# A change to a kernel

A Trainium2 kernel in Tile. Each change is traced through the code before it is run; then its result is given, and at the end why.

## The inputs

The reference program's inputs, by name, type and shape:

~~~text
x: float32 [4, 512, 512]
ctx_2048: float32 [4, 1024, 512]
mask_BxS2_bf1: bool [4, 1024]
L0_attn_wq_comp: float32 [512, 128]
L0_attn_wq_up: float32 [128, 2048]
L0_attn_wk: float32 [512, 128]
L0_attn_wv: float32 [512, 128]
L0_attn_q_norm_w: float32 [128]
L0_attn_k_norm_w: float32 [128]
L0_attn_sink_logit: float32 [16]
L0_attn_out_w1: float32 [4, 512, 512]
L0_attn_out_w2: float32 [2048, 512]
L0_xattn_Wq: float32 [512, 512]
L0_xattn_Wk: float32 [512, 128]
L0_xattn_Wv: float32 [512, 128]
L0_xattn_Wo: float32 [512, 512]
L0_ffn_w_gate: float32 [2048, 512]
L0_ffn_w_up: float32 [2048, 512]
L0_ffn_w_down: float32 [512, 2048]
~~~

## The kernel

This version passes the check below. Lines that stand in the diff are not repeated here, as marked.

~~~python
import math
from contextlib import ExitStack
import numpy as np
import concourse.bass as bass
import concourse.tile as tile
from concourse import mybir
from concourse.bass import ts
# ... lines 8 to 13 stand in the diff
AF = mybir.ActivationFunctionType
ALU = mybir.AluOpType
AX = mybir.AxisListType
PSUM = bass.MemoryType.PSUM
P = 128
B, T, D = 4, 512, 512
NT = B * T // P
QT = T // P
DC = D // P
G = 4
HG = 4
HEADS = G * HG
KEYS = 1024
KT = KEYS // P
DH = 32
FF = 2048
FC = FF // P
LN_EPS = 1e-5
RMS_EPS = 1e-6
Q_EPS = 1e-5
NEG = -1e30
# ... lines 35 to 49 stand in the diff
    const = ctx.enter_context(tc.tile_pool(name="const", bufs=1))
    resid = ctx.enter_context(tc.tile_pool(name="resid", bufs=1))
    small = ctx.enter_context(tc.tile_pool(name="small", bufs=4))
    xres = resid.tile([P, NT, D], F32, name="xres")
    for b in range(B):
        nc.sync.dma_start(
            out=xres[:, b * QT:(b + 1) * QT, :], in_=x[b].rearrange("(t p) d -> p t d", p=P)
        )
    ident = const.tile([P, P], F32, name="ident")
    make_identity(nc, ident)
    neghalf = const.tile([P, QT], F32, name="neghalf")
    nc.gpsimd.memset(neghalf, -0.5)
    def power_neg_half(dst, src):
        nc.gpsimd.tensor_tensor(dst, src, neghalf[:, :src.shape[1]], ALU.pow)
    def layernorm_stats(t0, n):
        stats = small.tile([P, QT, 6], F32, name="stats")
        mv = small.tile([P, QT, 2], F32, name="mv")
        veps = small.tile([P, QT], F32, name="veps")
        rstd = small.tile([P, QT], F32, name="rstd")
        for i in range(n):
            nc.vector.bn_stats(stats[:, i, :], xres[:, t0 + i, :])
            nc.vector.bn_aggr(mv[:, i, :], stats[:, i, :])
        nc.vector.tensor_scalar(veps[:, :n], mv[:, :n, 1], LN_EPS, None, ALU.add)
        power_neg_half(rstd[:, :n], veps[:, :n])
        return mv, rstd
    def normalize(dst, t, i, mv, rstd):
        nc.vector.tensor_scalar(
            dst, xres[:, t, :], mv[:, i, 0:1], rstd[:, i:i + 1], ALU.subtract, ALU.mult
        )
    def transpose_rows(pool, src, dst, tag="tr", copy=None):
        ps = pool.tile([P, DC, P], F32, tag=tag, name="tr_ps")
        for c in range(DC):
            nc.tensor.transpose(ps[:, c, :], src[:, ts(c, P)], ident)
        (copy or nc.scalar.copy)(dst, ps)
    with tc.tile_pool(name="aw", bufs=1) as aw, tc.tile_pool(name="akv", bufs=1) as akv:
        wqc_sb = aw.tile([P, DC, P], F32, name="wqc_sb")
        nc.sync.dma_start(out=wqc_sb, in_=wq_comp.rearrange("(c p) n -> p c n", p=P))
        wkv_sb = aw.tile([P, DC, 2 * P], F32, name="wkv_sb")
        nc.sync.dma_start(out=wkv_sb[:, :, 0:P], in_=wk.rearrange("(c p) n -> p c n", p=P))
        nc.sync.dma_start(out=wkv_sb[:, :, P:2 * P], in_=wv.rearrange("(c p) n -> p c n", p=P))
        cos_sb = aw.tile([P, QT, 64], F32, name="cos_sb")
        nc.sync.dma_start(out=cos_sb, in_=c_cos.rearrange("(t p) n -> p t n", p=P))
        sin_sb = aw.tile([P, QT, 64], F32, name="sin_sb")
        nc.sync.dma_start(out=sin_sb, in_=c_sin.rearrange("(t p) n -> p t n", p=P))
        wqu_sb = aw.tile([P, HEADS * P], F32, name="wqu_sb")
        nc.sync.dma_start(out=wqu_sb, in_=wq_up)
        kw_col = aw.tile([P, 1], F32, name="kw_col")
        nc.sync.dma_start(out=kw_col, in_=k_norm_w.rearrange("(p o) -> p o", o=1))
        qw_col = aw.tile([P, 1], F32, name="qw_col")
        nc.sync.dma_start(out=qw_col, in_=q_norm_w.rearrange("(p o) -> p o", o=1))
        nc.vector.tensor_scalar(qw_col, qw_col, 1.0 / math.sqrt(P), None, ALU.mult)
        sink_sb = aw.tile([P, HEADS], F32, name="sink_sb")
        nc.sync.dma_start(out=sink_sb, in_=sink.partition_broadcast(P))
        nsink_sb = aw.tile([P, HEADS], F32, name="nsink_sb")
        nc.vector.tensor_scalar(nsink_sb, sink_sb, -1.0, None, ALU.mult)
        older = aw.tile([P, P], F32, name="older")
        nc.gpsimd.memset(older, 0.0)
        nc.gpsimd.affine_select(
            out=older, in_=older, compare_op=ALU.is_ge, fill=1.0, base=0,
            pattern=[[-1, P]], channel_multiplier=1,
        )
        older_t = aw.tile([P, P], F32, name="older_t")
        nc.gpsimd.memset(older_t, 1.0)
        nc.gpsimd.affine_select(
            out=older_t, in_=older_t, compare_op=ALU.is_gt, fill=0.0, base=0,
            pattern=[[-1, P]], channel_multiplier=1,
        )
        newer_t = aw.tile([P, P], F32, name="newer_t")
        nc.gpsimd.memset(newer_t, 0.0)
        nc.gpsimd.affine_select(
            out=newer_t, in_=newer_t, compare_op=ALU.is_gt, fill=1.0, base=0,
            pattern=[[-1, P]], channel_multiplier=1,
        )
        neg_sb = aw.tile([P, P], F32, name="neg_sb")
        nc.gpsimd.memset(neg_sb, NEG)
        def heads(ap):
            return ap.unsqueeze(1).to_broadcast([P, HG, P])
        qcT = akv.tile([P, B * T], F32, name="qcT")
        kT = akv.tile([P, B * T], F32, name="kT")
        v_sb = akv.tile([P, NT, P], F32, name="v_sb")
        def rope_norm(work, dst, src, n, qt):
            sq = work.tile([P, n, P], F32, tag=f"sq{n}", name="sq")
            nc.scalar.activation(sq, src, AF.Square)
            ss = small.tile([P, HG], F32, tag="ss", name="ss")
            nc.vector.tensor_reduce(ss[:, :n], sq, AX.X, ALU.add)
            nc.vector.tensor_scalar(ss[:, :n], ss[:, :n], 1.0 / P, RMS_EPS, ALU.mult, ALU.add)
            rs = small.tile([P, HG], F32, tag="rs", name="rs")
            power_neg_half(rs[:, :n], ss[:, :n])
            def cols(t, lo, hi):
                return t[:, qt, lo:hi].unsqueeze(1).to_broadcast([P, n, hi - lo])
            ra = work.tile([P, n, 64], F32, tag=f"ra{n}", name="ra")
            rb = work.tile([P, n, 64], F32, tag=f"rb{n}", name="rb")
            nc.vector.tensor_tensor(ra, src[:, :, 0:64], cols(cos_sb, 0, 64), ALU.mult)
            nc.vector.tensor_tensor(rb[:, :, 0:32], src[:, :, 32:64], cols(sin_sb, 0, 32), ALU.mult)
            nc.vector.tensor_tensor(rb[:, :, 32:64], src[:, :, 0:32], cols(sin_sb, 32, 64), ALU.mult)
            nc.vector.tensor_tensor(ra, ra, rb, ALU.add)
            by = rs[:, :n].unsqueeze(2).to_broadcast([P, n, 64])
            nc.vector.tensor_tensor(dst[:, :, 0:64], ra, by, ALU.mult)
            nc.vector.tensor_tensor(dst[:, :, 64:P], src[:, :, 64:P], by, ALU.mult)
        with tc.tile_pool(name="a1", bufs=2) as a1, \
                tc.tile_pool(name="a1p", bufs=2, space=PSUM) as a1p:
            for b in range(B):
                hT = a1.tile([P, DC, T], F32, name="hT")
                mv, rstd = layernorm_stats(b * QT, QT)
                for i in range(QT):
                    h = a1.tile([P, D], F32, name="h")
                    normalize(h, b * QT + i, i, mv, rstd)
                    transpose_rows(a1p, h, hT[:, :, ts(i, P)])
                qc_ps = a1p.tile([P, T], F32, name="qc_ps")
                for c in range(DC):
                    nc.tensor.matmul(
                        qc_ps, lhsT=wqc_sb[:, c, :], rhs=hT[:, c, :], start=(c == 0), stop=(c == DC - 1)
                    )
                nc.scalar.copy(qcT[:, ts(b, T)], qc_ps)
                kn = a1.tile([P, QT, P], F32, name="kn")
                for i in range(QT):
                    kv_ps = a1p.tile([P, 2, P], F32, name="kv_ps")
                    for c in range(DC):
                        nc.tensor.matmul(
                            kv_ps, lhsT=hT[:, c, ts(i, P)], rhs=wkv_sb[:, c, :],
                            start=(c == 0), stop=(c == DC - 1),
                        )
                    nc.scalar.copy(v_sb[:, b * QT + i, :], kv_ps[:, 1, :])
                    rope_norm(a1, kn[:, i:i + 1, :], kv_ps[:, 0:1, :], 1, i)
                ktr = a1p.tile([P, QT, P], F32, tag="tr_ps", name="ktr")
                for i in range(QT):
                    nc.tensor.transpose(ktr[:, i, :], kn[:, i, :], ident)
                nc.vector.tensor_scalar(
                    kT[:, ts(b, T)], ktr.rearrange("p t k -> p (t k)"), kw_col, None, ALU.mult
                )
        with tc.tile_pool(name="a2w", bufs=2) as a2w, \
                tc.tile_pool(name="a2", bufs=2) as a2, \
                tc.tile_pool(name="a2mm", bufs=2, space=PSUM) as mm, \
                tc.tile_pool(name="a2tr", bufs=1, space=PSUM) as trp, \
                tc.tile_pool(name="a2sc", bufs=2, space=PSUM) as scp:
            def scores(g, b, qt):
                q_ps = mm.tile([P, HG, P], F32, tag="mm", name="q_ps")
                nc.tensor.matmul(
                    q_ps, lhsT=qcT[:, ts(b * QT + qt, P)], rhs=wqu_sb[:, ts(g, HG * P)],
                    start=True, stop=True,
                )
                qn = a2.tile([P, HG, P], F32, name="qn")
                rope_norm(a2, qn, q_ps, HG, qt)
                tr = trp.tile([P, HG, P], F32, tag="qtr", name="qtr")
                for h in range(HG):
                    nc.tensor.transpose(tr[:, h, :], qn[:, h, :], ident)
                qT = a2.tile([P, HG, P], F32, name="qT")
                nc.vector.tensor_scalar(qT, tr, qw_col, None, ALU.mult)
                sc = scp.tile([P, HG, 2 * P], F32, name="sc")
                first = 1 if qt == 0 else 0
                at = (b * QT + qt - 1 + first) * P
                for h in range(HG):
                    nc.tensor.matmul(
                        sc[:, h, first * P:], lhsT=qT[:, h, :], rhs=kT[:, at:(b * QT + qt + 1) * P],
                        start=True, stop=True,
                    )
                return sc
            def attend(g, b, qt, sc, attnT):
                s = a2.tile([P, HG, P], F32, name="s")
                nc.scalar.copy(s, sc[:, :, P:2 * P])
                nc.vector.copy_predicated(
                    s, heads(older.bitcast(U32)), heads(neg_sb) if qt == 0 else sc[:, :, 0:P]
                )
                nm = small.tile([P, HG], F32, tag="nm", name="nm")
                nc.vector.tensor_reduce(nm, s, AX.X, ALU.max, negate=True)
                nc.vector.tensor_tensor(nm, nm, nsink_sb[:, ts(g, HG)], ALU.min)
                p = a2.tile([P, HG, P], F32, name="p")
                den = small.tile([P, HG], F32, tag="den", name="den")
                for h in range(HG):
                    nc.scalar.activation(
                        p[:, h, :], s[:, h, :], AF.Exp, bias=nm[:, h:h + 1], accum_out=den[:, h:h + 1]
                    )
                es = small.tile([P, HG], F32, tag="es", name="es")
                nc.vector.tensor_tensor(es, nm, sink_sb[:, ts(g, HG)], ALU.add)
                nc.scalar.activation(es, es, AF.Exp)
                nc.vector.tensor_tensor(den, den, es, ALU.add)
                nc.vector.reciprocal(den, den)
                nc.vector.tensor_tensor(p, p, den.unsqueeze(2).to_broadcast([P, HG, P]), ALU.mult)
                ptr = trp.tile([P, HG, P], F32, tag="ptr", name="ptr")
                for h in range(HG):
                    nc.tensor.transpose(ptr[:, h, :], p[:, h, :], ident)
                pT = a2.tile([P, 2, HG, P], F32, name="pT")
                nc.vector.tensor_tensor(pT[:, 1], ptr, heads(newer_t), ALU.mult)
                if qt > 0:
                    nc.vector.tensor_tensor(pT[:, 0], ptr, heads(older_t), ALU.mult)
                av = mm.tile([P, HG, P], F32, tag="mm", name="av")
                t = b * QT + qt
                nc.tensor.matmul(av, lhsT=v_sb[:, t, :], rhs=pT[:, 1], start=True, stop=(qt == 0))
                if qt > 0:
                    nc.tensor.matmul(av, lhsT=v_sb[:, t - 1, :], rhs=pT[:, 0], start=False, stop=True)
                nc.scalar.copy(attnT[:, :, ts(qt, P)], av)
            def project(b, attnT, w1, w2):
                y1T = a2.tile([P, DC, T], F32, name="y1T", bufs=1)
                for oc in range(DC):
                    y1 = mm.tile([P, T], F32, tag="mm", name="y1")
                    for h in range(HG):
                        nc.tensor.matmul(
                            y1, lhsT=w1[:, h, ts(oc, P)], rhs=attnT[:, h, :],
                            start=(h == 0), stop=(h == HG - 1),
                        )
                    nc.scalar.copy(y1T[:, oc, :], y1)
                for qt in range(QT):
                    y2 = mm.tile([P, D], F32, tag="mm", name="y2")
                    for oc in range(DC):
                        nc.tensor.matmul(
                            y2, lhsT=y1T[:, oc, ts(qt, P)], rhs=w2[:, oc, :],
                            start=(oc == 0), stop=(oc == DC - 1),
                        )
                    t = b * QT + qt
                    nc.vector.tensor_tensor(xres[:, t, :], y2, xres[:, t, :], ALU.add)
            waiting = None
            units = [(g, b, qt) for g in range(G) for b in range(B) for qt in range(QT)]
            sc = scores(*units[0])
            for n, (g, b, qt) in enumerate(units):
                if b == 0 and qt == 0:
                    w1 = a2w.tile([P, HG, D], F32, name="w1")
                    nc.sync.dma_start(out=w1, in_=out_w1[g].rearrange("(c p) o -> p c o", p=P))
                    w2 = a2w.tile([P, DC, D], F32, name="w2")
                    nc.sync.dma_start(
                        out=w2, in_=out_w2[g * D:(g + 1) * D].rearrange("(c p) o -> p c o", p=P)
                    )
                if qt == 0:
                    attnT = a2.tile([P, HG, T], F32, name="attnT")
                after = scores(*units[n + 1]) if n + 1 < len(units) else None
                attend(g, b, qt, sc, attnT)
                sc = after
                if qt == 0 and waiting is not None:
                    project(*waiting)
                if qt == QT - 1:
                    waiting = (b, attnT, w1, w2)
            project(*waiting)
# ... lines 281 to 447 stand in the diff
    had = cw.tile([P, P], F32, name="had")
    nc.sync.dma_start(out=had, in_=c_had)
    ones = cw.tile([P, P], F32, name="ones")
    nc.gpsimd.memset(ones, 1.0)
    wgT = cw.tile([P, DC, FF], BF16, name="wgT")
    wuT = cw.tile([P, DC, FF], BF16, name="wuT")
    wdT = cw.tile([P, FC, D], BF16, name="wdT")
    steps = cw.tile([P, 3], F32, name="steps")
    with tc.tile_pool(name="c1", bufs=2) as c1, tc.tile_pool(name="c1p", bufs=2, space=PSUM) as c1p:
        for n, (w, dst) in enumerate(((w_gate, wgT), (w_up, wuT), (w_down, wdT))):
            nr, ncol = w.shape[0] // P, w.shape[1]
            raw = c1.tile([P, nr, ncol], F32, tag="raw", name="wraw")
            part = small.tile([P, 4], F32, tag="part", name="part")
            cut = nr // 4
            for k in range(4):
                nc.sync.dma_start(
                    out=raw[:, k * cut:(k + 1) * cut, :],
                    in_=w[k * cut * P:(k + 1) * cut * P].rearrange("(c p) n -> p c n", p=P),
                )
                nc.vector.tensor_reduce(
                    part[:, k:k + 1], raw[:, k * cut:(k + 1) * cut, :], AX.XY, ALU.add,
                    apply_absolute_value=True,
                )
            tot_ps = c1p.tile([P, 4], F32, name="tot_ps")
            nc.tensor.matmul(tot_ps, lhsT=ones, rhs=part, start=True, stop=True)
            mean = small.tile([P, 1], F32, tag="mean", name="mean")
            nc.vector.tensor_reduce(mean, tot_ps, AX.X, ALU.add)
            nc.vector.tensor_scalar(mean, mean, 1.0 / (FF * D), Q_EPS, ALU.mult, ALU.max)
            nc.vector.tensor_scalar(steps[:, n:n + 1], mean, 1.0 / 128.0, None, ALU.mult)
            inv = small.tile([P, 1], F32, tag="inv", name="inv")
            nc.vector.reciprocal(inv, mean)
            tern = c1.tile([P, nr, ncol], BF16, tag="tern", name="tern")
            for k in range(4):
                r = raw[:, k * cut:(k + 1) * cut, :]
                nc.vector.tensor_scalar(r, r, inv, -1.0, ALU.mult, ALU.max)
                nc.vector.tensor_scalar(r, r, 1.0, MAGIC, ALU.min, ALU.add)
                nc.vector.tensor_scalar(
                    tern[:, k * cut:(k + 1) * cut, :], r, MAGIC, None, ALU.subtract
                )
            step = min(8, nr)
            for c in range(ncol // P):
                for r0 in range(0, nr, step):
                    ps = c1p.tile([P, step, P], BF16, name="wtr")
                    for r in range(step):
                        nc.tensor.transpose(ps[:, r, :], tern[:, r0 + r, ts(c, P)], ident_b)
                    nc.scalar.copy(
                        dst[:, c, r0 * P:(r0 + step) * P], ps.rearrange("p r q -> p (r q)")
                    )
    with tc.tile_pool(name="c2", bufs=2) as c2, \
            tc.tile_pool(name="cgu", bufs=4, space=PSUM) as gup, \
            tc.tile_pool(name="ctr", bufs=2, space=PSUM) as ctr, \
            tc.tile_pool(name="cmm", bufs=2, space=PSUM) as cmm:
        def quantize(dst, src, tmp, amax, factor):
            inv = small.tile([P, 1], F32, tag="qinv", name="qinv")
            nc.vector.reciprocal(inv, amax)
            nc.vector.tensor_scalar(inv, inv, 128.0 * factor, None, ALU.mult)
            nc.vector.tensor_scalar(tmp, src, inv, MAGIC, ALU.mult, ALU.add)
            nc.vector.tensor_scalar(dst, tmp, MAGIC, 127.0, ALU.subtract, ALU.min)
        def rows_in(t, mv, rstd, i):
            h = c2.tile([P, D], F32, name="h3")
            normalize(h, t, i, mv, rstd)
            amax = small.tile([P, 1], F32, tag="amax", name="amax")
            nc.vector.tensor_reduce(amax, h, AX.X, ALU.max, apply_absolute_value=True)
            nc.vector.tensor_scalar(amax, amax, Q_EPS, None, ALU.max)
            xq = c2.tile([P, D], BF16, name="xq")
            quantize(xq, h, h, amax, 1.0)
            sgu = small.tile([P, 2], F32, tag="sgu", name="sgu")
            nc.vector.tensor_scalar(sgu, steps[:, 0:2], amax, None, ALU.mult)
            ps = ctr.tile([P, DC, P], BF16, tag="tr", name="xq_ps")
            for c in range(DC):
                nc.tensor.transpose(ps[:, c, :], xq[:, ts(c, P)], ident_b)
            xqT = c2.tile([P, DC, P], BF16, name="xqT")
            nc.vector.tensor_copy(xqT, ps)
            return xqT, sgu
        def gated(xqT, sgu):
            mid = c2.tile([P, FF], F32, name="mid")
            for n in range(FF // 512):
                g_ps = gup.tile([P, 512], F32, tag="gu", name="g_ps")
                u_ps = gup.tile([P, 512], F32, tag="gu", name="u_ps")
                for acc, w in ((g_ps, wgT), (u_ps, wuT)):
                    for c in range(DC):
                        nc.tensor.matmul(
                            acc, lhsT=xqT[:, c, :], rhs=w[:, c, ts(n, 512)],
                            start=(c == 0), stop=(c == DC - 1),
                        )
                sl = c2.tile([P, 512], F32, name="sl")
                nc.scalar.activation(sl, g_ps, AF.Silu, scale=sgu[:, 0:1])
                nc.vector.scalar_tensor_tensor(
                    mid[:, ts(n, 512)], u_ps, sgu[:, 1:2], sl, ALU.mult, ALU.mult
                )
            return mid
        def transform(mid):
            ya = c2.tile([P, FC, P], F32, name="ya")
            yb = c2.tile([P, FC, P], F32, name="yb")
            for q in range(FC // 4):
                mT = c2.tile([P, 4, P], F32, name="mT")
                transpose_rows(ctr, mid[:, ts(q, 512)], mT)
                y_ps = cmm.tile([P, 4, P], F32, tag="mm", name="y_ps")
                for k in range(4):
                    nc.tensor.matmul(y_ps[:, k, :], lhsT=mT[:, k, :], rhs=had, start=True, stop=True)
                nc.scalar.copy(ya[:, 4 * q:4 * q + 4, :], y_ps)
            src, dst = ya, yb
            for s in (1, 2, 4, 8):
                a, o = (
                    z.rearrange("p (n two s) i -> p n two (s i)", two=2, s=s) for z in (src, dst)
                )
                nc.vector.tensor_tensor(o[:, :, 0, :], a[:, :, 0, :], a[:, :, 1, :], ALU.add)
                nc.vector.tensor_tensor(o[:, :, 1, :], a[:, :, 0, :], a[:, :, 1, :], ALU.subtract)
                src, dst = dst, src
            y, tmp = (z.rearrange("p f i -> p (f i)") for z in (src, dst))
            amax = small.tile([P, 1], F32, tag="amax2", name="amax2")
            nc.vector.tensor_reduce(amax, y, AX.X, ALU.max, apply_absolute_value=True)
            nc.vector.tensor_scalar(amax, amax, HAD_SCALE, Q_EPS, ALU.mult, ALU.max)
            yq = c2.tile([P, FF], BF16, name="yq")
            quantize(yq, y, tmp, amax, HAD_SCALE)
            sd = small.tile([P, 1], F32, tag="sd", name="sd")
            nc.vector.tensor_tensor(sd, steps[:, 2:3], amax, ALU.mult)
            return yq, sd
        def down(t, yq, sd):
            yqT = c2.tile([P, FC, P], BF16, name="yqT")
            for q in range(2):
                ps = ctr.tile([P, 8, P], BF16, tag="tr", name="yq_ps")
                for k in range(8):
                    nc.tensor.transpose(ps[:, k, :], yq[:, ts(8 * q + k, P)], ident_b)
                nc.scalar.copy(yqT[:, 8 * q:8 * q + 8, :], ps)
            d_ps = cmm.tile([P, D], F32, tag="mm", name="d_ps")
            for f in range(FC):
                nc.tensor.matmul(
                    d_ps, lhsT=yqT[:, f, :], rhs=wdT[:, f, :], start=(f == 0), stop=(f == FC - 1)
                )
            res = c2.tile([P, D], F32, name="res")
            nc.vector.scalar_tensor_tensor(res, d_ps, sd, xres[:, t, :], ALU.mult, ALU.add)
            b, i = divmod(t, QT)
            nc.sync.dma_start(out=out[b, i * P:(i + 1) * P, :], in_=res)
        rows_q, mids, trans = {}, {}, {}
        for n in range(NT + 3):
            if n < NT:
                if n % QT == 0:
                    mv, rstd = layernorm_stats(n, QT)
                rows_q[n] = rows_in(n, mv, rstd, n % QT)
            if 0 <= n - 1 < NT:
                mids[n - 1] = gated(*rows_q.pop(n - 1))
            if 0 <= n - 2 < NT:
                trans[n - 2] = transform(mids.pop(n - 2))
            if 0 <= n - 3 < NT:
                down(n - 3, *trans.pop(n - 3))
def _shape_constants():
    f = np.float32
    inv = (f(1.0) / f(10000.0) ** (np.arange(0, 64, 2, dtype=f) / f(64))).astype(f)
    ang = np.arange(T, dtype=f)[:, None] * inv[None, :]
    cos, sin = np.cos(ang).astype(f), np.sin(ang).astype(f)
    had = np.ones((1, 1), f)
# ... lines 600 to 613 stand in the diff
    "x", "ctx_2048", "mask_BxS2_bf1", "L0_attn_wq_comp", "L0_attn_wq_up", "L0_attn_wk", "L0_attn_wv",
    "L0_attn_q_norm_w", "L0_attn_k_norm_w", "L0_attn_sink_logit", "L0_attn_out_w1", "L0_attn_out_w2",
    "L0_xattn_Wq", "L0_xattn_Wk", "L0_xattn_Wv", "L0_xattn_Wo",
    "L0_ffn_w_gate", "L0_ffn_w_up", "L0_ffn_w_down",
]
def kernel(**inputs):
    import concourse.bacc as _bacc
    import concourse.tile as _tile
    from concourse.bass_utils import run_bass_kernel_spmd as _run
    nc = _bacc.Bacc("TRN2", target_bir_lowering=False, num_devices=1)
    arrays, args = {}, []
    given = {name: np.ascontiguousarray(inputs[name]) for name in _INS}
    given["mask_BxS2_bf1"] = given["mask_BxS2_bf1"].view(np.uint8)
    for name, a in {**given, **_shape_constants()}.items():
        a = np.ascontiguousarray(a)
        arrays[f"in_{name}"] = a
        args.append(
            nc.dram_tensor(f"in_{name}", a.shape, mybir.dt.from_np(a.dtype), kind="ExternalInput").ap()
        )
    args.append(nc.dram_tensor("out_0", (B, T, D), F32, kind="ExternalOutput").ap())
    with _tile.TileContext(nc) as tc:
        decoder_layer(tc, *args)
    r = _run(nc, [arrays], core_ids=[0])
    return r.results[0]["out_0"]
~~~

## The check

Each version is built for the chip and then run in the instruction-level simulator with its race detector on. The run must end, and the outputs must be finite and agree with the reference within bounds. A version can fail by a data race, a semaphore race, a deadlock, NaN or inf, wrong values, a read of memory that it has not written, or a refusal by the build. The simulator fills memory that was never written with NaN and refuses most reads of bytes that still belong to an earlier tile. Tile gives a tile its slot at its first write; tiles of one tag take their slots in the order in which the code first writes them, while other ready work may be reordered; a deadlock over slots is found when the kernel is built.

## Change 1, to the kernel above

~~~diff
--- before.py
+++ after.py
@@ -8,6 +8,7 @@
 from concourse.masks import make_identity
 from concourse._compat import with_exitstack
 F32 = mybir.dt.float32
+F32R = mybir.dt.float32r
 BF16 = mybir.dt.bfloat16
 U32 = mybir.dt.uint32
 U8 = mybir.dt.uint8
@@ -35,15 +36,14 @@
 FAR = -(2.0 ** 100)
 MAGIC = 12582912.0
 HAD_SCALE = float(np.float32(1.0 / np.sqrt(FF)))
-R_POS, R_MASK, R_OFF = DH, DH + 1, DH + 2
-BLOCKS = (0, 64)
+R_POS, R_OFF, R_TOP = 3 * DH, 3 * DH + 2, 3 * DH + 3
 @with_exitstack
 def decoder_layer(
     ctx: ExitStack,
     tc: tile.TileContext,
     x, context, mask, wq_comp, wq_up, wk, wv, q_norm_w, k_norm_w, sink, out_w1, out_w2,
     xWq, xWk, xWv, xWo, w_gate, w_up, w_down,
-    c_cos, c_sin, c_had, c_qrows, c_ones, c_pos,
+    c_cos, c_sin, c_had, c_qrows, c_pos,
     out,
 ):
     nc = tc.nc
@@ -281,167 +281,262 @@
     with tc.tile_pool(name="bw", bufs=1) as bw, \
             tc.tile_pool(name="b1", bufs=1) as b1, \
             tc.tile_pool(name="b2", bufs=2) as b2, \
-            tc.tile_pool(name="bmisc", bufs=1, space=PSUM) as misc, \
-            tc.tile_pool(name="bsc", bufs=2, space=PSUM) as scp, \
-            tc.tile_pool(name="bpt", bufs=2, space=PSUM) as ptp, \
+            tc.tile_pool(name="bp", bufs=5) as bp, \
+            tc.tile_pool(name="bsm", bufs=2, space=PSUM) as smp, \
+            tc.tile_pool(name="bst", bufs=2, space=PSUM) as stp, \
             tc.tile_pool(name="bo", bufs=1, space=PSUM) as op:
         wk_sb = bw.tile([P, DC, P], F32, name="wk_sb")
         nc.sync.dma_start(out=wk_sb, in_=xWk.rearrange("(c p) n -> p c n", p=P))
         wv_sb = bw.tile([P, DC, P], F32, name="wv_sb")
         nc.sync.dma_start(out=wv_sb, in_=xWv.rearrange("(c p) n -> p c n", p=P))
-        wq_sb = bw.tile([P, DC, D], F32, name="wq_sb")
-        nc.sync.dma_start(out=wq_sb, in_=xWq.rearrange("(c p) n -> p c n", p=P))
-        wo_sb = bw.tile([P, DC, D], F32, name="wo_sb")
-        nc.sync.dma_start(out=wo_sb, in_=xWo.rearrange("(c p) n -> p c n", p=P))
-        mask_u8 = bw.tile([B, KEYS], U8, name="mask_u8")
+        wq_sb = bw.tile([P, HG, DC, P], F32, name="wq_sb")
+        for hh in range(HG):
+            for c in range(DC):
+                nc.sync.dma_start(
+                    out=wq_sb[:, hh, c].rearrange("p (g d) -> p g d", d=DH),
+                    in_=xWq[ts(c, P)].rearrange("p (g h d) -> p h g d", h=HG, d=DH)[:, hh],
+                )
+        wo_sb = bw.tile([P, HG, D], F32, name="wo_sb")
+        for g in range(G):
+            nc.sync.dma_start(
+                out=wo_sb[g * DH:(g + 1) * DH],
+                in_=xWo[g * P:(g + 1) * P].rearrange("(h d) n -> d h n", d=DH),
+            )
+        ones32 = bw.tile([P, DH], F32, name="ones32")
+        nc.gpsimd.memset(ones32, 1.0)
+        mask_u8 = b1.tile([B, KEYS], U8, tag="h2T", name="mask_u8")
         nc.sync.dma_start(out=mask_u8, in_=mask)
-        rows = bw.tile([B, 2, KEYS], F32, name="rows")
-        nc.sync.dma_start(out=rows[:, 0, :], in_=c_pos.partition_broadcast(B))
-        mask_f = rows[:, 1, :]
+        pos_f = b2.tile([B, KEYS], F32, tag="kL", name="pos_f")
+        nc.sync.dma_start(out=pos_f, in_=c_pos.partition_broadcast(B))
+        rows = bw.tile([32 + B, KEYS], F32R, name="rows")
+        mask_f = b1.tile([B, KEYS], F32, tag="cxT", name="mask_f")
         nc.vector.tensor_copy(mask_f, mask_u8)
         some = bw.tile([B, 1], F32, name="some")
         nc.vector.tensor_reduce(some, mask_f, AX.X, ALU.max)
         nc.vector.tensor_scalar(mask_f, mask_f, 1.0, -FAR, ALU.subtract, ALU.mult)
-        nc.vector.tensor_scalar(mask_f, mask_f, some, None, ALU.mult)
-        nc.vector.tensor_scalar(rows[:, 0, :], rows[:, 0, :], some, None, ALU.mult)
-        some_ps = misc.tile([P, B], F32, tag="misc", name="some_ps")
+        nc.vector.tensor_scalar(rows[32:32 + B, :], mask_f, some, None, ALU.mult)
+        nc.vector.tensor_scalar(rows[0:B, :], pos_f, some, None, ALU.mult)
+        some_ps = smp.tile([P, B], F32, tag="sm", name="some_ps")
         nc.tensor.matmul(
             some_ps, lhsT=some.to_broadcast([B, P]), rhs=ident[:B, :B], start=True, stop=True
         )
         some_all = bw.tile([P, B], F32, name="some_all")
         nc.vector.tensor_copy(some_all, some_ps)
-        qas, kas = [], []
+        def move(out, in_):
+            nc.sync.dma_start(out=out.bitcast(F32), in_=in_.bitcast(F32))
+        qss = []
+        for hh in range(HG):
+            qs = bw.tile([P, G, T], F32R, name=f"qs{hh}")
+            cq = b1.tile([R_OFF - R_POS + 1, G, T], F32, tag="h2T", name="cq")
+            nc.sync.dma_start(out=cq, in_=c_qrows[hh])
+            cqr = b1.tile([R_OFF - R_POS + 1, G, T], F32R, tag="cxT", name="cqr")
+            nc.vector.tensor_copy(cqr, cq)
+            move(qs[R_POS:R_OFF + 1, :, :], cqr)
+            qss.append(qs)
+        kss = []
+        one_f = b1.tile([2, KEYS], F32R, tag="kH", name="one_f")
+        nc.gpsimd.memset(one_f.bitcast(F32), 1.0)
         for n in range(2):
-            qa = b1.tile([P, HEADS, T], F32, name=f"qa{n}")
-            ka = b1.tile([P, 2, KEYS], F32, name=f"ka{n}")
-            nc.gpsimd.memset(qa, 0.0)
-            nc.gpsimd.memset(ka, 0.0)
-            for j, lo in enumerate(BLOCKS):
-                nc.sync.dma_start(out=ka[lo + R_OFF:lo + R_OFF + 1, :, :], in_=c_ones)
-                for g in range(j, G, 2):
-                    nc.sync.dma_start(
-                        out=qa[lo + R_POS:lo + R_OFF + 1, ts(g, HG), :], in_=c_qrows[:, ts(g, HG), :]
-                    )
-            qas.append(qa)
-            kas.append(ka)
+            ks = bw.tile([P, G, KEYS], F32R, name=f"ks{n}")
+            for g in range(G):
+                move(ks[R_TOP:R_TOP + 2, g, :], one_f)
+            kss.append(ks)
+        def transpose4(src, dst, copy):
+            ps = smp.tile([P, DC, P], F32, tag="sm", name="tr_ps")
+            for c in range(DC):
+                nc.tensor.transpose(ps[:, c, :], src[:, ts(c, P)], ident)
+            copy(dst, ps)
         def keys_values(b):
-            ka = kas[b % 2]
+            ks = kss[b % 2]
+            kH = b1.tile([P, KEYS], F32R, name="kH")
+            kL = b2.tile([P, KEYS], F32R, name="kL")
             va = b2.tile([P, KT, P], F32, name="va")
-            for lo in BLOCKS:
-                for r, row in ((R_POS, 0), (R_MASK, 1)):
-                    nc.sync.dma_start(
-                        out=ka[lo + r:lo + r + 1, :, :],
-                        in_=rows[b:b + 1, row, :].unsqueeze(1).to_broadcast([1, 2, KEYS]),
-                    )
+            kv[b] = ks, kL, va
+            for g in range(G):
+                for r, row in ((R_POS, b), (R_POS + 1, b), (R_OFF, 32 + b)):
+                    move(ks[r:r + 1, g, :], rows[row:row + 1, :])
             for hf in range(2):
-                cx = b1.tile([P, QT, D], F32, name="cx")
-                nc.sync.dma_start(
-                    out=cx, in_=context[b, hf * T:(hf + 1) * T].rearrange("(t p) d -> p t d", p=P)
-                )
                 cxT = b1.tile([P, DC, T], F32, name="cxT")
                 for i in range(QT):
-                    transpose_rows(
-                        misc, cx[:, i, :], cxT[:, :, ts(i, P)], tag="misc",
-                        copy=nc.vector.tensor_copy if i % 2 else nc.scalar.copy,
-                    )
-                k_ps = misc.tile([P, T], F32, tag="misc", name="k_ps")
+                    cx = b2.tile([P, D], F32, name="cx")
+                    at = hf * T + i * P
+                    nc.sync.dma_start(out=cx, in_=context[b, at:at + P])
+                    transpose4(
+                        cx, cxT[:, :, ts(i, P)],
+                        nc.vector.tensor_copy if i % 2 else nc.scalar.copy,
+                    )
+                    yield
+                k_ps = smp.tile([P, T], F32, tag="sm", name="k_ps")
                 for c in range(DC):
                     nc.tensor.matmul(
                         k_ps, lhsT=wk_sb[:, c, :], rhs=cxT[:, c, :], start=(c == 0), stop=(c == DC - 1)
                     )
-                for g in range(G):
-                    lo = BLOCKS[g % 2]
-                    nc.vector.tensor_scalar(
-                        ka[lo:lo + DH, g // 2, ts(hf, T)], k_ps[g * DH:(g + 1) * DH, :],
-                        some_all[g * DH:(g + 1) * DH, b:b + 1], None, ALU.mult,
-                    )
-                v_ps = misc.tile([P, QT, P], F32, tag="misc", name="v_ps")
+                at = ts(hf, T)
+                nc.scalar.activation(kH[:, at], k_ps, AF.Copy, scale=some_all[:, b:b + 1])
+                nc.vector.scalar_tensor_tensor(
+                    kL[:, at], k_ps, some_all[:, b:b + 1], kH[:, at].bitcast(F32),
+                    ALU.mult, ALU.subtract,
+                )
+                yield
+                v_ps = smp.tile([P, QT, P], F32, tag="sm", name="v_ps")
                 for i in range(QT):
                     for c in range(DC):
                         nc.tensor.matmul(
                             v_ps[:, i, :], lhsT=cxT[:, c, ts(i, P)], rhs=wv_sb[:, c, :],
                             start=(c == 0), stop=(c == DC - 1),
                         )
+                    if i % 2:
+                        yield
                 nc.scalar.copy(va[:, hf * QT:(hf + 1) * QT, :], v_ps)
-            return ka, va
-        def queries(b):
-            qa = qas[b % 2]
+            for g in range(G):
+                for r, src in ((0, kH), (32, kL), (64, kH)):
+                    move(ks[r:r + DH, g, :], src[g * DH:(g + 1) * DH, :])
+            yield
+        def rows_of(b):
             hT = b1.tile([P, DC, T], F32, name="h2T")
+            hTs[b] = hT
             mv, rstd = layernorm_stats(b * QT, QT)
             for i in range(QT):
-                h = b2.tile([P, D], F32, name="h2")
+                h = b1.tile([P, D], F32, name="h2")
                 normalize(h, b * QT + i, i, mv, rstd)
-                transpose_rows(misc, h, hT[:, :, ts(i, P)], tag="misc")
-            for g in range(G):
-                q_ps = misc.tile([P, T], F32, tag="misc", name="q2_ps")
-                for c in range(DC):
-                    nc.tensor.matmul(
-                        q_ps, lhsT=wq_sb[:, c, ts(g, P)], rhs=hT[:, c, :],
-                        start=(c == 0), stop=(c == DC - 1),
-                    )
-                lo = BLOCKS[g % 2]
-                for hh in range(HG):
-                    dst = qa[lo:lo + DH, g * HG + hh, :]
-                    src = q_ps[hh * DH:(hh + 1) * DH, :]
-                    if hh % 2:
-                        nc.scalar.activation(dst, src, AF.Copy, scale=1.0 / math.sqrt(DH))
-                    else:
-                        nc.vector.tensor_scalar(dst, src, 1.0 / math.sqrt(DH), None, ALU.mult)
-            return qa
-        def context_scores(ka, qa, qt, h):
-            sc = scp.tile([P, KEYS], F32, name="sc2")
-            for n in range(2):
-                nc.tensor.matmul(
-                    sc[:, ts(n, T)], lhsT=qa[:, h, ts(qt, P)], rhs=ka[:, h // HG // 2, ts(n, T)],
-                    start=True, stop=True,
-                )
-            return sc
-        def weigh(va, sc, h, den, o_ps):
-            nm = small.tile([P, 1], F32, tag="nm2", name="nm2")
-            nc.vector.tensor_reduce(nm, sc, AX.X, ALU.max, negate=True)
-            p = b2.tile([P, KEYS], F32, name="p2")
-            nc.scalar.activation(p, sc, AF.Exp, bias=nm, accum_out=den[:, h:h + 1])
-            pT = b2.tile([P, KT, P], F32, name="pT2")
-            for n, copy in enumerate((nc.scalar.copy, nc.vector.tensor_copy)):
-                ps = ptp.tile([P, KT // 2, P], F32, name="pT_ps")
-                for k in range(KT // 2):
-                    nc.tensor.transpose(ps[:, k, :], p[:, ts(n * KT // 2 + k, P)], ident)
-                copy(pT[:, n * KT // 2:(n + 1) * KT // 2, :], ps)
-            g = h // HG
-            for kt in range(KT):
-                nc.tensor.matmul(
-                    o_ps[:, h, :], lhsT=pT[:, kt, :], rhs=va[:, kt, ts(g, DH)],
-                    start=(kt == 0), stop=(kt == KT - 1),
-                )
-        def output(t, den, o_ps):
-            nc.vector.reciprocal(den, den)
-            o = b2.tile([P, HEADS, DH], F32, name="o2")
-            nc.vector.tensor_tensor(o, o_ps, den.unsqueeze(2).to_broadcast([P, HEADS, DH]), ALU.mult)
-            oT = b2.tile([P, DC, P], F32, name="oT")
-            transpose_rows(misc, o.rearrange("p h d -> p (h d)"), oT, tag="misc")
-            y_ps = misc.tile([P, D], F32, tag="misc", name="xo_ps")
+                transpose4(h, hT[:, :, ts(i, P)], nc.scalar.copy)
+                yield
+        def queries(b, hh):
+            qs = qss[hh]
+            qH = b2.tile([P, T], F32R, name="qH")
+            qL = b2.tile([P, T], F32R, name="qL")
+            q_ps = smp.tile([P, T], F32, tag="sm", name="q2_ps")
             for c in range(DC):
                 nc.tensor.matmul(
-                    y_ps, lhsT=oT[:, c, :], rhs=wo_sb[:, c, :], start=(c == 0), stop=(c == DC - 1)
-                )
-            nc.vector.tensor_tensor(xres[:, t, :], y_ps, xres[:, t, :], ALU.add)
-        state = [(*keys_values(0), queries(0))]
-        units = [(b, qt, h) for b in range(B) for qt in range(QT) for h in range(HEADS)]
-        sc = context_scores(state[0][0], state[0][2], 0, 0)
-        for n, (b, qt, h) in enumerate(units):
-            if (qt, h) == (2, 0) and b + 1 < B:
-                state.append((*keys_values(b + 1), queries(b + 1)))
-            if h == 0:
-                den = small.tile([P, HEADS], F32, tag="den2", name="den2")
-                o_ps = op.tile([P, HEADS, DH], F32, name="o_ps")
-            after = None
-            if n + 1 < len(units):
-                nb, nqt, nh = units[n + 1]
-                after = context_scores(state[nb][0], state[nb][2], nqt, nh)
-            weigh(state[b][1], sc, h, den, o_ps)
-            sc = after
-            if h == HEADS - 1:
-                output(b * QT + qt, den, o_ps)
+                    q_ps, lhsT=wq_sb[:, hh, c], rhs=hTs[b][:, c, :],
+                    start=(c == 0), stop=(c == DC - 1),
+                )
+            nc.scalar.activation(qH, q_ps, AF.Copy, scale=1.0 / math.sqrt(DH))
+            nc.vector.scalar_tensor_tensor(
+                qL, q_ps, 1.0 / math.sqrt(DH), qH.bitcast(F32), ALU.mult, ALU.subtract
+            )
+            for g in range(G):
+                for r, src in ((0, qH), (32, qH), (64, qL)):
+                    move(qs[r:r + DH, g, :], src[g * DH:(g + 1) * DH, :])
+            qLs[b, hh] = qL
+            nms[b, hh] = small.tile([P, QT, G, 2], F32, tag="nm2", name="nm2")
+        def row_max(b, hh, qt, g, hf):
+            s_ps = smp.tile([P, T], F32, tag="sm", name="s_ps")
+            nc.tensor.matmul(
+                s_ps, lhsT=qss[hh][0:R_TOP, g, ts(qt, P)], rhs=kv[b][0][0:R_TOP, g, ts(hf, T)],
+                start=True, stop=True,
+            )
+            nc.vector.tensor_reduce(
+                nms[b, hh][:, qt, g, hf:hf + 1], s_ps, AX.X, ALU.max, negate=True
+            )
+        def shift(b, hh):
+            nm = nms[b, hh]
+            full = small.tile([P, QT, G], F32, tag="nm3", name="nm3")
+            nc.vector.tensor_reduce(full, nm, AX.X, ALU.min)
+            halves = small.tile([P, QT, G, 2], F32, tag="nmh", name="nmh")
+            hi = halves[:, :, :, 0]
+            nc.vector.tensor_copy(hi.bitcast(F32R), full)
+            nc.vector.tensor_tensor(halves[:, :, :, 1], full, hi, ALU.subtract)
+            ps = smp.tile([2 * G, T], F32, tag="sm", name="nm_ps")
+            for qt in range(QT):
+                nc.tensor.transpose(
+                    ps[:, ts(qt, P)], halves[:, qt].rearrange("p g h -> p (g h)"), ident
+                )
+            nmT = b1.tile([2 * G, T], F32R, name="nmT")
+            nc.vector.tensor_copy(nmT, ps)
+            for g in range(G):
+                move(qss[hh][R_TOP:R_TOP + 2, g, :], nmT[2 * g:2 * g + 2, :])
+        def weights(b, hh, kt, j):
+            ks, kL, _ = kv[b]
+            st = stp.tile([P, 2, T], F32, name="st")
+            for i in range(2):
+                g = 2 * j + i
+                nc.tensor.matmul(
+                    st[:, i, :], lhsT=ks[0:R_TOP + 2, g, ts(kt, P)], rhs=qss[hh][0:R_TOP + 2, g, :],
+                    start=True, stop=False,
+                )
+            for i in range(2):
+                at = slice((2 * j + i) * DH, (2 * j + i + 1) * DH)
+                nc.tensor.matmul(
+                    st[:, i, :], lhsT=kL[at, ts(kt, P)], rhs=qLs[b, hh][at, :],
+                    start=False, stop=True,
+                )
+            p = bp.tile([P, 2, T], F32, name="p2")
+            nc.scalar.activation(p, st, AF.Exp)
+            return p
+        def weigh(b, kt, ps, o_ps, den_ps):
+            va = kv[b][2]
+            for acc, of in ((o_ps, va), (den_ps, None)):
+                for g in range(G):
+                    at = slice(g * DH, (g + 1) * DH)
+                    nc.tensor.matmul(
+                        acc[at, :], lhsT=ones32 if of is None else of[:, kt, at],
+                        rhs=ps[g // 2][:, g % 2, :], start=(kt == 0), stop=(kt == KT - 1),
+                    )
+        def finish_set(hh, o_ps, den_ps):
+            rec = b1.tile([P, T], F32, name="rec")
+            nc.vector.reciprocal(rec, den_ps)
+            oT = b2.tile([P, T], F32, tag=f"oT{hh}", name="oT", bufs=1)
+            nc.vector.tensor_tensor(oT, o_ps, rec, ALU.mult)
+            return oT
+        def output(b, oTs):
+            for qt in range(QT):
+                y_ps = smp.tile([P, D], F32, tag="sm", name="xo_ps")
+                for hh in range(HG):
+                    nc.tensor.matmul(
+                        y_ps, lhsT=oTs[hh][:, ts(qt, P)], rhs=wo_sb[:, hh, :],
+                        start=(hh == 0), stop=(hh == HG - 1),
+                    )
+                t = b * QT + qt
+                nc.vector.tensor_tensor(xres[:, t, :], y_ps, xres[:, t, :], ALU.add)
+        kv, hTs, qLs, nms = {}, {}, {}, {}
+        def ready(n):
+            b, hh = divmod(n, HG)
+            queries(b, hh)
+            yield
+            for g in range(G):
+                for qt in range(QT):
+                    for hf in range(2):
+                        row_max(b, hh, qt, g, hf)
+                        if hf:
+                            yield
+            shift(b, hh)
+        def batch(b):
+            yield from keys_values(b)
+            yield from rows_of(b)
+        def drain(*its):
+            for it in its:
+                for _ in it:
+                    pass
+        def take(it, n):
+            for _ in range(n):
+                next(it, None)
+        drain(batch(0), ready(0))
+        oTs, coming = {}, None
+        for n in range(B * HG):
+            b, hh = divmod(n, HG)
+            if hh == 1 and b + 1 < B:
+                coming = batch(b + 1)
+            follow = ready(n + 1) if n + 1 < B * HG else iter(())
+            o_ps = op.tile([P, T], F32, name="o_ps")
+            den_ps = op.tile([P, T], F32, name="den_ps")
+            before = None
+            for kt in range(KT):
+                if coming is not None and hh < 3:
+                    take(coming, 2)
+                take(follow, 3)
+                ps = [weights(b, hh, kt, j) for j in range(2)]
+                if before is not None:
+                    weigh(b, kt - 1, before, o_ps, den_ps)
+                before = ps
+            drain(follow)
+            weigh(b, KT - 1, before, o_ps, den_ps)
+            if hh == 2 and coming is not None:
+                drain(coming)
+                coming = None
+            oTs[hh] = finish_set(hh, o_ps, den_ps)
+            if hh == HG - 1:
+                output(b, oTs)
     cw = ctx.enter_context(tc.tile_pool(name="cw", bufs=1))
     ident_b = cw.tile([P, P], BF16, name="ident_b")
     nc.vector.tensor_copy(ident_b, ident)
@@ -600,14 +695,14 @@
     while had.shape[0] < P:
         had = np.block([[had, had], [had, -had]])
     slopes = (f(2.0 ** -0.5) ** np.arange(1, 17, dtype=f)).astype(f)
-    at = np.arange(T, dtype=f)
-    qrows = np.stack([np.stack([np.full(T, m, f), np.ones(T, f), -m * at]) for m in slopes], 1)
+    high = (slopes.view(np.uint32) & np.uint32(0xFFFFF000)).view(f)
+    parts = np.stack([high, slopes - high, np.ones(HEADS, f)])
+    qrows = np.repeat(parts.reshape(3, G, HG, 1).transpose(2, 0, 1, 3), T, 3)
     return {
         "c_cos": np.concatenate([cos, cos], 1),
         "c_sin": np.concatenate([-sin, sin], 1),
         "c_had": had,
         "c_qrows": qrows,
-        "c_ones": np.ones((1, 2, KEYS), f),
         "c_pos": np.arange(KEYS, dtype=f),
     }
 _INS = [
~~~

### Trace

1. The hunks, in order.
 - Hunk 1 adds `F32R`.
 - Hunk 2 sets `R_POS, R_OFF, R_TOP` = 96, 98, 99 and drops `c_ones`.
 - Hunk 3 rewrites cross attention. Its pools are `bw`, `b1` (bufs 1), `b2` (bufs 2) and `bp` (bufs 5). In PSUM they are `bsm` (tag `sm`, bufs 2), `bst` (bufs 2) and `bo` (`o_ps`, `den_ps`). Queries and keys become split F32R tiles `qs0..3` and `ks0..1`. Scores are computed transposed, and preparation runs as generators: `keys_values`, `rows_of`, `ready`.
 - Hunk 4 builds `c_qrows` with shape (HG, 3, G, T).

2. Is there PSUM space? `sm` is [P, 512] F32, 2 slots of one bank. `st` is [P, 2, 512], 2 slots of two banks. `o_ps` and `den_ps` take one each. 2 + 4 + 2 = 8 banks, exactly the eight that exist.

3. Is there SBUF space? Bytes per partition:
 - `xres` 32768, const 544.
 - `small`: 20 tags of 32-byte-padded tiles, 928 × 4 = 3712.
 - `bw`: 2048 + 2048 + 8192 + 8192 + 128 + 4096 + 64 + 4·8192 + 2·16384 = 90304.
 - `b1`: h2T 8192, cxT 8192, kH 4096, h2, nmT and rec 2048 each, 26624.
 - `b2`: kL 8192, va 8192, cx, qH and qL 4096 each, four oT at 2048, 36864.
 - `bp`: 5 × 4096 = 20480.

 The sum is 211296. The Trainium skill's SBUF page gives about 208 KiB usable. It fits with about 1,500 bytes left.

4. Do the augmented rows agree? `qs` rows 96..98 receive high slope, low slope and 1. `ks` rows 96 and 97 receive `rows[b]` (position) and row 98 receives `rows[32 + b]` (mask). `ks` rows 99 and 100 receive ones, and `qs` rows 99 and 100 receive the two halves of the negated maximum. Rows 0, 32 and 64 pair qH·kH, qH·kL and qL·kH, and `kL[at]` with `qLs` adds qL·kL. `row_max` reads `0:R_TOP` and so excludes the shift rows. The dropped `-m * at` is constant along a softmax row. Positions up to 1023 and the 12-bit slope pieces are short mantissas. The arithmetic is consistent.

5. Are the narrow matmuls legal? `kL[at]` starts at partitions 0, 32, 64 and 96, and `acc[at, :]` likewise. The tensor engine page admits those four start positions. Can the two 32-row matmuls of one `st` collide? They write `st[:, 0]` and `st[:, 1]`, two different banks. In `weigh` the four groups share a bank but occupy different quadrants, whose accumulation bits are independent. For F32R, `move` bitcasts both ends to F32, so no casting DMA arises. Whether the builder wants a rounding producer directly in front of an F32R operand is not visible in these lines.

6. Are the double-buffered tiles sufficient? `qL` has 2 slots; `(b, hh)` is used while `(b, hh+1)` is prepared, so two are live. `p2` has at most four live of five. `v_ps` is held across a yield, but it is one `sm` slot and `s_ps` can rotate through the other. These close.

7. The single-slot tag `h2T`: can `rows_of(b + 1)` start while `hTs[b]` is still needed? `queries(b, hh)` reads `rhs=hTs[b][:, c, :]`. The calls come from `follow = ready(n + 1)`: during n=0 `queries(0, 1)`, during n=1 `queries(0, 2)`, during n=2 `queries(0, 3)`. So the last reader of `hTs[0]` is traced in n=2.

8. When is `rows_of(1)` traced? `coming = batch(1)` is made at n=1 (`hh == 1`). Each `kt` calls `take(coming, 2)`. `keys_values` yields, per half, 4 (context tiles) + 1 (after kL) + 2 (`if i % 2`) = 7. Two halves give 14, and the last yield makes 15. Eight trips of `kt` make 16 `next` calls. Call 16, at n=1, kt=7, therefore enters `rows_of(1)`: it creates the new `h2T`, normalizes row tile 0, transposes it into an `sm` tile (call it ps0) and issues `nc.scalar.copy` into `hT[:, :, ts(0, P)]`. That copy is the first write of the new `h2T`.

9. In n=1, `ready(2)` has 1 + 16 yields and is taken 3 per `kt`, so it is exhausted at kt=5. No `sm` tile comes from it after ps0. At n=2, kt=0 the order in code is `take(coming, 2)` and only then `take(follow, 3)`. Calls 17 and 18 trace row tiles 1 and 2 (ps1, ps2). Only afterwards does `queries(0, 3)` trace `q2_ps`. The `sm` order is therefore ps0, ps1, ps2, q2_ps.

10. Does a slot cycle result? The copy of ps0 into the new `h2T` needs the only `h2T` slot, which the tile of batch 0 releases after its last reader, the matmuls of `queries(0, 3)`. Those matmuls write `q2_ps`, which needs an `sm` slot after ps2 has received one. `sm` has two slots: ps0 holds one and ps1 the other. Each is released only by its copy into the new `h2T`, and both copies wait for that slot. So ps2 gets no slot, `q2_ps` gets none, `queries(0, 3)` cannot run and the old `h2T` is never released.

11. Could reordering break it? Ready work from other tags, such as `weights` and `weigh` of set 1, can proceed, but it releases neither `sm` nor `h2T`. The earlier `sm` tiles (`s_ps`, `nm_ps`, `v_ps`) free their slots, and ps0 and ps1 then take them in code order. For `q2_ps` to run it would have to be first written before ps2, against the tag's order. `b1` tag `h2` has one slot too, but it is freed by the transposes of ps0 and then of ps1, so it does not stop ps1 from taking its slot. The cycle stands.

12. Other places, briefly. The setup tiles that borrow `h2T`, `cxT`, `kH` and `kL` are all read before the next tile of their tag is first written in code. `kv[b]` is set on the first `next` of `keys_values`, ahead of its use. `oT{hh}` with bufs=1 is reused only after `output(b)` is traced. None of these forms another cycle.

13. Forecast: the space sums and operand positions close, with the F32R producer rule left open as a smaller risk. The certain fault is that `rows_of(1)` enters one step too early, at call 16, before `queries(0, 3)` has been traced, with one `h2T` slot and two `sm` slots. The slots wait on each other, and the build should report a deadlock.

Verdict before the run: it deadlocks (chance of passing: 4 in 100).

### Result

The version deadlocked.

~~~text
DeadlockException: Deadlock detected!
Tile cx_7651 (needed by I-7652, InstDMACopy from kernel.py::363) is waiting for a slot of tag 'cx' (without tag= or offset=, a tile's tag is its name) of pool 'b2' (bufs=2); all of that tag's slots are held by cx_7587, cx_7595.
Tile h2T_6516 (needed by I-6538, InstTensorCopy from kernel.py::348) is waiting for a slot of tag 'h2T' (without tag= or offset=, a tile's tag is its name) of pool 'b1' (bufs=1); all of that tag's slots are held by h2T_5594.
Tile tr_ps_6585 (needed by I-6586, InstMatmult from kernel.py::347) is waiting for a slot of tag 'sm' of pool 'bsm' (bufs=2); all of that tag's slots are held by tr_ps_6533, tr_ps_6577.
Tile h2_6639 (needed by I-6640, InstTensorScalarPtr from kernel.py::76) is waiting for a slot of tag 'h2' (without tag= or offset=, a tile's tag is its name) of pool 'b1' (bufs=1); all of that tag's slots are held by h2_6583.
If the tiles on a line above must be live at the same time, raise bufs= for their tag or give some of them another tag.
  line 729, in kernel: with _tile.TileContext(nc) as tc:
~~~

## Trying a fix

Steps 8 to 10 found it: `h2T_6516`, first written by I-6538, waits for the slot of `h2T_5594`, whose last reader needs an `sm` slot behind `tr_ps_6585`, while `tr_ps_6533` and `tr_ps_6577` hold both. Tracing `queries(b, 3)` before `rows_of(b + 1)` removes the cycle.

~~~diff
--- before.py
+++ after.py
@@ -517,5 +517,7 @@
             b, hh = divmod(n, HG)
             if hh == 1 and b + 1 < B:
-                coming = batch(b + 1)
+                coming = keys_values(b + 1)
+            elif hh == 2 and b + 1 < B:
+                coming = rows_of(b + 1)
             follow = ready(n + 1) if n + 1 < B * HG else iter(())
             o_ps = op.tile([P, T], F32, name="o_ps")
@@ -523,7 +525,7 @@
             before = None
             for kt in range(KT):
+                take(follow, 3)
                 if coming is not None and hh < 3:
                     take(coming, 2)
-                take(follow, 3)
                 ps = [weights(b, hh, kt, j) for j in range(2)]
                 if before is not None:
~~~

Sixteen calls exhaust the fifteen yields of `keys_values` in set 1. In set 2 the first call of `follow` traces `queries(b, 3)` before `rows_of(b + 1)` starts, and the existing drain finishes it before `ready` of the next batch. In code order at most two `sm` tiles are live, `v_ps` and one closed tile. No storage is added. The F32R producer rule and the 32-row matmuls, which the deadlock may have hidden, remain the main risk. Chance of passing: 70 in 100.

The patched version passed the check.

The run confirms that the cycle is gone and that no second fault that the check finds lay behind it; the patched version was not run on a chip. The patch cures the fault for the check. It gives up the overlap of row tile 0 of `rows_of(b + 1)` with set 1. Neither hunk was run alone. By the slot count the second hunk is the one that breaks the cycle. With the first alone, set 2 would still trace row tiles 0 and 1 before `q2_ps`, and they would hold both `sm` slots. With the second alone, row tile 0 would hold one slot and `q2_ps` would get the other.

The drain does not finish `rows_of(b + 1)`, as the text before the run says: it has four yields, so `take(coming, 2)` ends it at kt=2 of set 2, and the drain finds nothing left.

## Why change 1 failed

The rule comes from the stated slot behaviour: a tile takes its slot at its first write, in code order within a tag. So the tiles that between them hold all the slots of a tag must not all wait for something that only a later tile of that tag can release.

Before the change, `queries(b)` wrote `h2T` and traced all its reads within one call. The generators split the two, and where the generators were made, their yields and the place and rate of the `take` calls then decided whether the next batch's rows came after the last query set.

On a chip. The build stops while the instructions are being ordered, so no program exists and nothing reaches a chip.

The trace in hindsight. Steps 8 to 10 decided it: 15 yields, call 16, then two row tiles ahead of `q2_ps`.

Step 13 is false in "enters one step too early, at call 16": three calls, 16, 17 and 18, precede `queries(0, 3)`. Call 16 alone leaves one `sm` slot free for `q2_ps`; call 17 fills it. Step 10 has this right.

The F32R producer doubt in step 5 rested on an unseen builder rule; the patched version, which leaves those lines as they are, passed.

To carry over. When generators interleave preparation with main work, count the `next` calls to the trip where a single-slot tile's next version is first written. Check that the old version's last reader, with any tile of a shared tag it needs, is traced before tiles that wait on that slot fill the tag.
